# Gated sparsemax cross-attention followed by a capacity-limited mixture of experts

A Trainium2 kernel in raw Bass, and a series of changes to it. Each change is traced through the code, then its result is given.

The kernel normalises the input, builds queries on PE, and attends in chunks of 128 tokens for two batch halves `s`, each with three PSUM banks of scores `S[s]` and one bank `X[s]` for sums and transposes. In every step ACT takes the relu of the scores, PE sums it per head into `X[s]`, DVE's `newton` turns the sums into a threshold step, PE transposes it into `XT[s]`, DVE's `turned` copies it out, and PE's `move` shifts the scores. At a chunk's end PE forms the output and one more sum, and DVE reads that sum from `X[s]` to track how far each row is from 1; a longer `general` pass runs if the first has not converged. Counting semaphores such as `q.relu`, `q.sum`, `q.step`, `q.stc`, `q.x1` and `q.res` order the engines, some of them seeded so that chunk 0 passes. A second normalisation, routing and a two-matrix expert layer follow.

## The inputs

The reference program's inputs, by name, type and shape:

~~~text
x: float32 [2, 1024, 256]
ctx_1024: float32 [2, 77, 256]
g_xattn: float32 [1]
g_ffn: float32 [1]
L0_xattn_Wq: float32 [256, 256]
L0_xattn_bq: float32 [256]
L0_xattn_Wk: float32 [256, 256]
L0_xattn_bk: float32 [256]
L0_xattn_Wv: float32 [256, 256]
L0_xattn_bv: float32 [256]
L0_xattn_Wo: float32 [256, 256]
L0_xattn_bo: float32 [256]
L0_ffn_router_w: float32 [8, 256]
L0_ffn_w1: float32 [8, 256, 1024]
L0_ffn_b1: float32 [8, 1024]
L0_ffn_w2: float32 [8, 1024, 256]
L0_ffn_b2: float32 [8, 256]
~~~

## The kernel

This version passes the check below. Parts that the changes do not touch are left out, as marked.

~~~python
from contextlib import ExitStack
import numpy as np
import concourse.bass as bass
from concourse import mybir
ALU = mybir.AluOpType
ACT = mybir.ActivationFunctionType
F32 = mybir.dt.float32
BF16 = mybir.dt.bfloat16
FP16 = mybir.dt.float16
I32 = mybir.dt.int32
U32 = mybir.dt.uint32
AX_X = mybir.AxisListType.X
P = 128
B = 2
T = 1024
N = B * T
D = 256
DH = D // P
H = 16
HD = D // H
HH = H // DH
L = 77
E = 8
F = 1024
FT = F // P
CAP = -(-3 * N // (2 * E))
CT = CAP // P
NCH = N // P
CB = T // P
KT = -(-HH * L // P)
KW = KT * P
W = DH * KW
NT = DH * KT
EPS = 1e-5
PIECES = ((0, 4), (4, NT))
COARSE = 4
FINE = 2
GENERAL = 32
LIMIT = 1e-10
GUESS = (0.0497, -0.1, 0.22)
C_ID = 0
C_TRI = C_ID + P
C_ONE = C_TRI + P
C_HEAD = C_ONE + P
C_IND = C_HEAD + HH
C_IOTA = C_IND + NT * H
C_REV = C_IOTA + E
C_BASE = C_REV + E
C_ROW = C_BASE + E
C_ALL = C_ROW + 1
def constants():
    c = np.zeros((P, C_ALL), np.float32)
    neg = np.zeros((2 * H, W), np.float32)
    r = np.arange(P)
    c[:, C_ID:C_ID + P] = np.eye(P)
    c[:, C_TRI:C_TRI + P] = r[:, None] < r[None, :]
    c[:, C_ONE:C_ONE + P] = 1
    c[:, C_HEAD:C_HEAD + HH] = r[:, None] // HD == np.arange(HH)
    hk = np.arange(KW)
    head = np.where(hk < HH * L, hk // L, -1)
    sel = (np.arange(L)[:, None] == np.where(head >= 0, hk % L, -1)).astype(np.float32)
    for g in range(DH):
        hg = np.where(head >= 0, head + g * HH, -1)
        ind = hg.reshape(KT, P).T[:, :, None] == np.arange(H)
        c[:, C_IND + g * KT * H:C_IND + (g + 1) * KT * H] = ind.reshape(P, KT * H)
        neg[:, g * KW:(g + 1) * KW] = np.where(hg[None, :] == np.arange(2 * H)[:, None] % H, -1, 0)
    c[:, C_IOTA:C_IOTA + E] = np.arange(E)
    c[:, C_REV:C_REV + E] = E - np.arange(E)
    c[:, C_BASE:C_BASE + E] = np.arange(E) * CAP
    c[:, C_ROW] = E * CAP + r
    return {"cst": c, "sel": sel, "neg": neg}
class Link:
    def __init__(self, eng, sem):
        self.eng, self.sem, self.n, self.base = eng, sem, 0, 0
    def at(self, base):
        self.base, self.n = base, 0
    def __call__(self, ins):
        self.n += 1
        ins.then_inc(self.sem, 1)
        self.eng.wait_ge(self.sem, self.base + self.n)
def flamingo_layer(nc, x_d, ctx_d, gx_d, gf_d, wq_d, bq_d, wk_d, bk_d, wv_d, bv_d, wo_d, bo_d,
                   rw_d, w1_d, b1_d, w2_d, b2_d, cst_d, sel_d, neg_d, out_d):
    with ExitStack() as ctx:
        def sb(name, shape, dt=F32):
            return ctx.enter_context(nc.sbuf_tensor(name, shape, dt))
        def psum(name, shape, dt=F32):
            return ctx.enter_context(nc.psum_tensor(name, shape, dt))
        def sem(name):
            return ctx.enter_context(nc.semaphore(name))
        def sems(name, n=B):
            return [sem(f"{name}{i}") for i in range(n)]
        cst = sb("cst", [P, C_ALL])
        ident = cst[:, C_ID:C_ID + P]
        identb = sb("identb", [P, P], BF16)
        trib = sb("trib", [P, P], BF16)
        onesb = sb("onesb", [P, P], BF16)
# ... lines 97 to 99 left out
        indh = sb("indh", [P, NT, H], FP16)
        negb = sb("negb", [P, W], BF16)
        nega = sb("nega", [P, W], BF16)
        wq = sb("wq", [P, DH, D])
# ... lines 104 to 125 left out
        KB = sb("KB", [P, B, W])
        VB = sb("VB", [P, B, NT, P])
        x = sb("x", [P, NCH, D])
        x1 = sb("x1", [P, NCH, D])
        stats = sb("stats", [P, NCH, 6])
        mv = sb("mv", [P, NCH, 2])
        sd = sb("sd", [P, NCH])
        rs = sb("rs", [P, NCH])
# ... lines 134 to 170 left out
        buf_d = nc.dram_tensor("dispatch_rows", [E * CAP + P, D], F32).ap()
        eo_d = nc.dram_tensor("expert_rows", [E * CAP, D], F32).ap()
        S = [psum(f"S{s}", [P, 3 * 512]) for s in range(B)]
        X = [psum(f"X{s}", [P, 512]) for s in range(B)]
        XT = [X[s][0:2 * H, 64:128].bitcast(BF16) for s in range(B)]
        s_cst = sem("s_cst")
        s_x = sems("s_x", 4)
        s_wk = sem("s_wk")
        s_w = sem("s_w")
# ... lines 180 to 201 left out
        s_sd = sem("s_sd")
        s_var = sem("s_var")
        s_xn = sems("s_xn")
        s_xt = sems("s_xt")
# ... lines 206 to 237 left out
        class Attention:
            def __init__(self, name, steps):
                self.general, self.steps = name == "g", steps
                self.score = sems(name + "_score")
                self.relu = sems(name + "_relu")
# ... lines 243 to 245 left out
                self.stT = sems(name + "_stT")
                self.stc = sems(name + "_stc")
                self.fin = sems(name + "_fin")
                self.res = sems(name + "_res")
                self.o = sems(name + "_o")
                self.oc = sems(name + "_oc")
# ... lines 252 to 254 left out
                self.link = sem(name + "_link")
                self.SC = 2 * (steps + 1)
                self.MK = 2 * (steps - (not self.general))
                self.SM = steps + 1
            def masked(self, k):
                return self.general or k > 0
            def fine(self, k):
                return self.general or k >= COARSE
            def rows(self, k):
                return 2 * H if self.fine(k) else H
            def masks(self, k):
                return 2 * k if self.general else 2 * (k - 1)
            def loop(self, eng, body):
                if self.general:
                    with eng.Fori(0, self.steps) as k:
                        body(k)
                else:
                    for k in range(self.steps):
                        body(k)
        first = Attention("a", COARSE + FINE)
        general = Attention("g", GENERAL)
        def unless_converged(eng):
            eng.wait_ge(s_flag, 1)
            return eng.If(eng.value_load(flagi[0:1, 0:1], min_val=0, max_val=1) > 0)
        block = ctx.enter_context(nc.Block())
        halves = lambda w: w.rearrange("(k p) n -> p k n", p=P)
        one = lambda ap, n: ap.rearrange("(a n) -> a n", a=1)
        @block.sync
        def _(sp):
# ... lines 284 to 288 left out
            for k in range(4):
                sp.dma_start(x[:, 4 * k:4 * k + 4, :], x_v[:, 4 * k:4 * k + 4, :]).then_inc(s_x[k], 16)
            sp.dma_start(wq[:], halves(wq_d)).then_inc(s_w, 16)
            sp.dma_start(wo[:], halves(wo_d)).then_inc(s_w, 16)
# ... lines 293 to 297 left out
            def load_w1(e, s):
                sp.dma_start(w1[:, s], w1_d[bass.ds(e, 1)].rearrange("a (k p) f -> p (a k) f", p=P)).then_inc(s_w1[s], 16)
            def load_w2(e, s):
                sp.dma_start(w2[:, s], w2_d[bass.ds(e, 1)].rearrange("a (k p) d -> p (a k) d", p=P)).then_inc(s_w2[s], 16)
                sp.dma_start(b2b[:, s, :], b2_d[bass.ds(e, 1), :].to_broadcast([P, D])).then_inc(s_b2[s], 16)
            def load_rows(e, s):
                sp.dma_start(bufr[:, s], buf_d[bass.ds(e * CAP, CAP), :].rearrange("(c p) d -> p c d", p=P)).then_inc(s_buf[s], 16)
# ... lines 305 to 310 left out
            def store(e, s):
                sp.wait_ge(s_eoc, CT * (e + 2))
                sp.dma_start(eo_d[bass.ds(e * CAP, CAP), :].rearrange("(c p) d -> p c d", p=P), eo[:, s]).then_inc(s_eod[s], 16)
# ... lines 314 to 352 left out
        def _(act):
            for s in range(B):
                act.sem_inc(s_qc[s], 1)
                act.sem_inc(s_n2p[s], 1)
                for q in (first, general):
                    act.sem_inc(q.relu[s], q.SC)
            act.sem_inc(s_ge, FT)
# ... lines 360 to 377 left out
            nc.scalar.copy(vs[:].rearrange("l b d -> l (b d)"), S[1][0:L, 0:B * D]).then_inc(s_vs, 1)
            act.wait_ge(s_var, 1)
            nc.scalar.activation(sd[:], mv[:, :, 1], ACT.Sqrt, bias=eps[:, 0:1]).then_inc(s_sd, 1)
            def turned_input(i, s):
                act.wait_ge(s_xt[s], i + 2)
                nc.scalar.copy(xnT[:, s].rearrange("p k t -> p (k t)"), X[s][:, 0:D]).then_inc(s_xc[s], 1)
            def queries(i, s):
                act.wait_ge(s_qp[s], i + 1)
                nc.scalar.activation(qT[:, 0, bass.ds(i * P + T * s, P)], S[s][:, 0:P], ACT.Identity,
                                     bias=bqs[:, 0:1], scale=HD ** -0.5)
                nc.scalar.activation(qT[:, 1, bass.ds(i * P + T * s, P)], S[s][:, P:2 * P], ACT.Identity,
                                     bias=bqs[:, 1:2], scale=HD ** -0.5).then_inc(s_qc[s], 1)
# ... lines 390 to 397 left out
            def attend(q):
                def relu(i, s, k, out):
                    for n, (a, b) in enumerate(PIECES):
                        act.wait_ge(q.score[s], q.SC * i + 2 * k + n + 1)
                        nc.scalar.activation(out[:, s, a * P:b * P], S[s][:, a * P:b * P], ACT.Relu).then_inc(q.relu[s], 1)
                with act.Fori(0, CB) as i:
                    def step(k):
                        for s in range(B):
                            relu(i, s, k, r16)
                    q.loop(act, step)
                    for s in range(B):
                        relu(i, s, q.steps, r32)
                    for s in range(B):
                        act.wait_ge(q.o[s], i + 1)
                        nc.scalar.copy(oT[:, s].rearrange("p g t -> p (g t)"), S[s][:, 512:512 + D]).then_inc(q.oc[s], 1)
            attend(first)
            with unless_converged(act):
                attend(general)
            act.wait_ge(s_var, 2)
            nc.scalar.activation(sd[:], mv[:, :, 1], ACT.Sqrt, bias=eps[:, 0:1]).then_inc(s_sd, 1)
            with act.Fori(0, CB) as i:
                for s in range(B):
                    act.wait_ge(s_n2t[s], i + 2)
                    nc.scalar.copy(xnT[:, s].rearrange("p k t -> p (k t)"), X[s][:, 0:D]).then_inc(s_n2c[s], 1)
                    act.wait_ge(s_n2[s], i + 1)
                    nc.scalar.copy(x[:, bass.ds(i + CB * s, 1), :], xn[:, s:s + 1, :]).then_inc(s_n2p[s], 1)
            act.wait_ge(s_sh, 1)
            nc.scalar.activation(t3[:].rearrange("p c e -> p (c e)"), t3[:].rearrange("p c e -> p (c e)"), ACT.Exp).then_inc(s_ex, 1)
            with act.Fori(0, E) as e:
                for f in range(FT):
                    act.wait_ge(s_h, FT * e + f + 1)
                    nc.scalar.activation(hT[:, f, :], S[0][:, (f % 2) * 512:(f % 2) * 512 + CAP], ACT.Gelu,
                                         bias=b1T[:, bass.ds(FT * e + f, 1)]).then_inc(s_ge, 1)
        @block.vector
        def _(dve):
            for s in range(B):
                dve.sem_inc(s_lgc[s], 1)
                for q in (first, general):
                    dve.sem_inc(q.x1[s], 1)
                    dve.sem_inc(q.res[s], 1)
            dve.sem_inc(s_btc, DH)
            dve.sem_inc(s_eoc, CT)
            link = Link(dve, s_vl)
            nc.vector.memset(eps[:], EPS)
            nc.vector.memset(off[:], 0.0)
            nc.vector.memset(nega[:], 0.0)
            nc.vector.memset(negb[:], 0.0)
            link(nc.vector.memset(partsT[:], 0.0))
            dve.wait_ge(s_cst, 16)
            nc.vector.tensor_copy(identb[:], ident)
            nc.vector.tensor_copy(trib[:], cst[:, C_TRI:C_TRI + P])
            nc.vector.tensor_copy(onesb[:], cst[:, C_ONE:C_ONE + P])
            nc.vector.tensor_copy(indb[:], ind32)
            link(nc.vector.tensor_copy(indh[:], ind32))
            def norm_scales():
                for c in range(NCH):
                    ins = nc.vector.bn_aggr(mv[:, c, :], stats[:, c, :])
                ins.then_inc(s_var, 1)
            for k in range(4):
                dve.wait_ge(s_x[k], 16)
                for c in range(4 * k, 4 * k + 4):
                    ins = nc.vector.bn_stats(stats[:, c, :], x[:, c, :])
            link(ins)
            norm_scales()
            dve.wait_ge(s_smT, 1)
            nc.vector.tensor_copy(bcol[:], X[0][:, 0:4])
            nc.vector.tensor_copy(rwT[:].rearrange("p k e -> p (k e)"), X[0][:, 8:8 + DH * E])
            link(nc.vector.tensor_copy(b1T[:], X[0][:, 64:64 + E * FT]))
            nc.vector.tensor_scalar(bqs[:], bcol[:, 0:DH], HD ** -0.5, None, ALU.mult).then_inc(s_smc, 1)
            dve.wait_ge(s_kp, 1)
            for n in range(B * DH):
                b, g = divmod(n, DH)
                ins = nc.vector.tensor_scalar(kT[:, b, g, :], S[0][:, n * P:n * P + L], bcol[:, DH + g:DH + g + 1], None,
                                              ALU.add, ALU.add, accum_out=ksum[:, n:n + 1])
            link(ins)
            link(nc.vector.tensor_scalar(ksum[:], ksum[:], 1.0 / L, None, ALU.mult))
            for n in range(B * DH):
                b, g = divmod(n, DH)
                ins = nc.vector.tensor_scalar(kT[:, b, g, :], kT[:, b, g, :], ksum[:, n:n + 1], None, ALU.subtract)
            ins.then_inc(s_kc, 1)
            dve.wait_ge(s_kc, 1)
            dve.wait_ge(s_kb, 1)
            for n in range(B * DH):
                b, g = divmod(n, DH)
                nc.vector.tensor_tensor(KB[:, b, g * KW:g * KW + HH * L].rearrange("p (h l) -> p h l", h=HH),
                                        kT[:, b, g, :].unsqueeze(1).to_broadcast([P, HH, L]),
                                        cst[:, C_HEAD:C_HEAD + HH].unsqueeze(2).to_broadcast([P, HH, L]), ALU.mult)
            for g in range(DH):
                dve.wait_ge(s_sp, g + 1)
                for b in range(B):
                    ins = nc.vector.tensor_tensor(
                        VB[:, b, g * KT:(g + 1) * KT, :].rearrange("p t (h d) -> p t h d", d=HD),
                        S[g][:, 0:KT * D].rearrange("p (t b h d) -> p t b h d", b=B, d=HD, h=HH)[:, :, b],
                        ind32[:, g * KT:(g + 1) * KT, g * HH:(g + 1) * HH].unsqueeze(3).to_broadcast([P, KT, HH, HD]), ALU.mult)
            ins.then_inc(s_vc, 1)
            dve.wait_ge(s_tg, 1)
            nc.vector.tensor_scalar(bob[:], bob[:], tg[:, 0:1], None, ALU.mult).then_inc(s_bob, 1)
            dve.wait_ge(s_neg, 16)
            nc.vector.tensor_copy(negb[0:2 * H, :], neg32[:])
            link(nc.vector.tensor_copy(nega[0:H, :], neg32[0:H, :]))
            dve.wait_ge(s_sd, 1)
            link(nc.vector.reciprocal(rs[:], sd[:]))
            with dve.Fori(0, CB) as i:
                for s in range(B):
                    c = i + CB * s
                    dve.wait_ge(s_xt[s], i + 1)
                    nc.vector.tensor_scalar(xn[:, s:s + 1, :], x[:, bass.ds(c, 1), :], mv[:, bass.ds(c, 1), 0:1].squeeze(2),
                                            rs[:, bass.ds(c, 1)], ALU.subtract, ALU.mult).then_inc(s_xn[s], 1)
            def attend(q):
                link = Link(dve, q.link)
                fine_links, coarse_links, guess_links, end_links = 3, 2, 1, 2
                per_chunk = B * (end_links + (q.steps * fine_links if q.general else
                                              guess_links + (COARSE - 1) * coarse_links + FINE * fine_links))
                def mask(i, s, k, n):
                    if not q.masked(k):
                        return
                    cols = slice(PIECES[n][0] * P, PIECES[n][1] * P)
                    dve.wait_ge(q.relu[s], q.SC * (i + 1) + 2 * k + n + 1)
                    ins = nc.vector.tensor_scalar(msk[:, s, cols], r16[:, s, cols], 0.0, None, ALU.is_gt)
                    if q.fine(k):
                        ins = nc.vector.scalar_tensor_tensor(rlo[:, s, cols], S[s][:, cols], 0.0, r16[:, s, cols],
                                                             ALU.max, ALU.subtract)
                    ins.then_inc(q.mask[s], 1)
                def newton(i, s, k, before):
                    link.at(per_chunk * i + before)
                    dve.wait_ge(q.sum[s], q.SM * i + k + 1)
                    total, count = X[s][:, 0:H], X[s][:, H:2 * H]
                    if not q.masked(k):
                        link(nc.vector.tensor_scalar(step[:, s, :], total, GUESS[0], GUESS[1], ALU.mult, ALU.add))
                        nc.vector.tensor_scalar(parts[:, s, 0:H], step[:, s, :], GUESS[2], None, ALU.min).then_inc(q.step[s], 1)
                    else:
                        link(nc.vector.tensor_scalar(cnt[:, s, :], count, 1.0, None, ALU.max))
                        link(nc.vector.reciprocal(cnt[:, s, :], cnt[:, s, :]))
                        if not q.fine(k):
                            nc.vector.scalar_tensor_tensor(parts[:, s, 0:H], total, -1.0, cnt[:, s, :],
                                                           ALU.add, ALU.mult).then_inc(q.step[s], 1)
                        else:
                            nc.vector.scalar_tensor_tensor(parts[:, s, 0:H], total, -1.0, cnt[:, s, :], ALU.add, ALU.mult)
                            link(nc.vector.scalar_tensor_tensor(step[:, s, :], total, -1.0, cnt[:, s, :], ALU.add, ALU.mult))
                            nc.vector.tensor_tensor(parts[:, s, H:2 * H], step[:, s, :], parts[:, s, 0:H],
                                                    ALU.subtract).then_inc(q.step[s], 1)
                    return link.n
                def turned(i, s, k):
                    dve.wait_ge(q.stT[s], q.steps * i + k + 1)
                    nc.vector.tensor_copy(partsT[0:q.rows(k), s, :], XT[s][0:q.rows(k), :]).then_inc(q.stc[s], 1)
                with dve.Fori(0, CB) as i:
                    if q.general:
                        with dve.Fori(0, q.steps) as k:
                            for s in range(B):
                                mask(i, s, k, 0)
                                mask(i, s, k, 1)
                                assert newton(i, s, k, B * fine_links * k + fine_links * s) == fine_links
                                turned(i, s, k)
                        before = B * fine_links * q.steps
                    else:
                        before = 0
                        for k in range(q.steps):
                            for s in range(B):
                                mask(i, s, k, 1)
                                before += newton(i, s, k, before)
                                if (s, k) != (B - 1, q.steps - 1):
                                    mask(i, 1 - s, k + s, 0)
                                turned(i, s, k)
# ... lines 561 to 567 left out
                    for s in range(B):
                        c = i + CB * s
                        dve.wait_ge(q.y[s], i + 1)
                        if not q.general:
                            dve.wait_ge(s_xb, B * i + s + 1)
                        nc.vector.scalar_tensor_tensor(x1[:, bass.ds(c, 1), :], S[s][:, 1024:1024 + D].unsqueeze(1), tg[:, 0:1],
                                                       x[:, bass.ds(c, 1), :], ALU.mult, ALU.add).then_inc(q.x1[s], 1)
                    for s in range(B):
                        dve.wait_ge(q.sum[s], q.SM * (i + 1))
                        nc.vector.tensor_scalar(step[:, s, :], X[s][:, 0:H], -1.0, None, ALU.add).then_inc(q.res[s], 1)
                    for s in range(B):
                        c = i + CB * s
                        dve.wait_ge(q.x1[s], i + 2)
                        nc.vector.bn_stats(stats[:, bass.ds(c, 1), :].squeeze(1), x1[:, bass.ds(c, 1), :].squeeze(1)).then_inc(q.st, 1)
                    for s in range(B):
                        dve.wait_ge(q.res[s], i + 2)
                        link(nc.vector.tensor_tensor(rest[:, s, :], step[:, s, :], step[:, s, :], ALU.mult))
                        link(nc.vector.tensor_tensor(off[:, s, :], off[:, s, :], rest[:, s, :], ALU.max))
                    assert q.general or link.n + before == per_chunk
                dve.wait_ge(q.st, NCH)
            dve.wait_ge(s_zero, 32)
# ... lines 589 to 593 left out
            with unless_converged(dve):
                attend(general)
            norm_scales()
            dve.wait_ge(s_sd, 2)
            link(nc.vector.reciprocal(rs[:], sd[:]))
            def norm(i, s):
                c = i + CB * s
                dve.wait_ge(s_n2t[s], i + 1)
                dve.wait_ge(s_n2p[s], i + 1)
                nc.vector.tensor_scalar(xn[:, s:s + 1, :], x1[:, bass.ds(c, 1), :], mv[:, bass.ds(c, 1), 0:1].squeeze(2),
                                        rs[:, bass.ds(c, 1)], ALU.subtract, ALU.mult).then_inc(s_n2[s], 1)
            def logits(i, s):
                dve.wait_ge(s_lgp[s], i + 1)
                nc.vector.tensor_copy(lg[:, bass.ds(i + CB * s, 1), :], S[s][:, 0:E].unsqueeze(1)).then_inc(s_lgc[s], 1)
# ... lines 608 to 660 left out
        def _(pe):
            mm = nc.tensor.matmul
            def acc(out, lhsT, rhs, first):
                return mm(out, lhsT, rhs, start=first, stop=True, skip_group_check=True)
            for s in range(B):
                pe.sem_inc(s_xt[s], 1)
# ... lines 667 to 677 left out
                nc.tensor.transpose(X[0][:, 8 + k * E:8 + (k + 1) * E], rw[:, k * P:(k + 1) * P], ident[0:E, 0:E])
            nc.tensor.transpose(X[0][:, 64:64 + E * FT], b1r[:], ident[0:E * FT, 0:E * FT]).then_inc(s_smT, 1)
            pe.wait_ge(s_cxc, 1)
            pe.wait_ge(s_wk, 16)
            for n in range(B * DH):
                b, g = divmod(n, DH)
                for k in range(DH):
                    last = mm(S[0][:, n * P:n * P + L], wk[:, k, g * P:(g + 1) * P], cxT[:, b, k, :], start=k == 0, stop=k == DH - 1)
            last.then_inc(s_kp, 1)
            pe.wait_ge(s_w, 48)
            for b in range(B):
                out = S[1][0:L, b * D:(b + 1) * D]
                for k in range(DH):
                    mm(out, cxT[:, b, k, :], wv[:, k, :], start=k == 0, stop=False)
                last = mm(out, ones_row[:, 0:L], bvr[:], start=False, stop=True)
            last.then_inc(s_vp, 1)
            pe.wait_ge(s_kc, 1)
            pe.wait_ge(s_vs, 1)
            pe.wait_ge(s_sel, 16)
            for g in range(DH):
                for t in range(KT):
                    last = mm(S[g][:, t * D:(t + 1) * D].rearrange("p (b c) -> p b c", b=B), sel[:, t * P:(t + 1) * P],
                              vs[:, :, g * P:(g + 1) * P], start=True, stop=True)
                last.then_inc(s_sp, 1)
            pe.wait_ge(s_smc, 1)
            pe.wait_ge(s_vc, 1)
            def turn_input(i, s):
                pe.wait_ge(s_xn[s], i + 1)
                for k in range(DH):
                    last = nc.tensor.transpose(X[s][:, k * P:(k + 1) * P], xn[:, s, k * P:(k + 1) * P], ident)
                last.then_inc(s_xt[s], 1)
            def queries(i, s):
                pe.wait_ge(s_xc[s], i + 1)
                pe.wait_ge(s_qc[s], i + 1)
                for g in range(DH):
                    for k in range(DH):
                        last = mm(S[s][:, g * P:(g + 1) * P], wq[:, k, g * P:(g + 1) * P], xnT[:, s, k, :],
                                  start=k == 0, stop=k == DH - 1)
                last.then_inc(s_qp[s], 1)
            for s in range(B):
                turn_input(0, s)
            with pe.Fori(0, CB - 1) as i:
                for s in range(B):
                    queries(i, s)
                    turn_input(i + 1, s)
            for s in range(B):
                queries(CB - 1, s)
            for s in range(B):
                pe.wait_ge(s_qc[s], CB + 1)
            def attend(q):
                def scores(i, s):
                    pe.wait_ge(q.relu[s], q.SC * (i + 1))
                    pe.wait_ge(q.x1[s], i + 1)
                    for a, b in PIECES:
                        for t in range(a, b):
                            last = acc(S[s][:, t * P:(t + 1) * P], KB[:, s, t * P:(t + 1) * P],
                                       qT[:, t // KT, bass.ds(i * P + T * s, P)], t % 4 == 0)
                        last.then_inc(q.score[s], 1)
                def add(out, s, part, ind, n, first=False):
                    for t in range(*PIECES[n]):
                        last = acc(out, part[:, s, t * P:(t + 1) * P], ind[:, t, :], first and t == 0)
                    return last
                def sums(i, s, k):
                    if q.general or k == 0:
                        pe.wait_ge(q.res[s], i + 1)
                    for n in range(2):
                        pe.wait_ge(q.relu[s], q.SC * (i + 1) + 2 * k + n + 1)
                        last = add(X[s][:, 0:H], s, r16, indb, n, n == 0)
                        if q.masked(k):
                            pe.wait_ge(q.mask[s], q.MK * i + q.masks(k) + n + 1)
                            last = add(X[s][:, H:2 * H], s, msk, indb, n)
                        if q.fine(k):
                            last = add(X[s][:, 0:H], s, rlo, indh, n)
                    last.then_inc(q.sum[s], 1)
                def result_sums(i, s):
                    pe.wait_ge(q.fin[s], 2 * i + 2)
                    for n in range(2):
                        add(X[s][:, 0:H], s, r16, indb, n, n == 0)
                        last = add(X[s][:, 0:H], s, rlo, indh, n)
                    last.then_inc(q.sum[s], 1)
                def turn(i, s, k):
                    pe.wait_ge(q.step[s], q.steps * i + k + 1)
                    nc.tensor.transpose(XT[s][0:q.rows(k), :], parts[:, s, 0:q.rows(k)], identb[:]).then_inc(q.stT[s], 1)
                def move(i, s, k):
                    neg = negb if q.fine(k) else nega
                    pe.wait_ge(q.stc[s], q.steps * i + k + 1)
                    for a, b in PIECES:
                        for t in range(a, b):
                            last = acc(S[s][:, t * P:(t + 1) * P], neg[:, t * P:(t + 1) * P], partsT[:, s, :], False)
                        last.then_inc(q.score[s], 1)
                def keep_warm(s, k, n):
                    if q.general or k == 0:
                        return
                    for _ in range(n):
                        mm(X[s][:, 128:512], identb[:], negb[:, 0:512 - 128], start=True, stop=True)
                with pe.Fori(0, CB) as i:
                    for s in range(B):
                        scores(i, s)
                    def step(k):
                        sums(i, 0, k)
                        keep_warm(1, k, 4)
                        turn(i, 0, k)
                        sums(i, 1, k)
                        move(i, 0, k)
                        keep_warm(0, k, 3)
                        turn(i, 1, k)
                        move(i, 1, k)
                    q.loop(pe, step)
                    for s in range(B):
                        pe.wait_ge(q.relu[s], q.SC * (i + 2))
                        for t in range(NT):
                            g = t // KT
                            last = acc(S[s][:, 512 + g * P:512 + (g + 1) * P], VB[:, s, t, :], r32[:, s, t * P:(t + 1) * P], t == 0)
                        last.then_inc(q.o[s], 1)
                    for s in range(B):
                        result_sums(i, s)
                    for s in range(B):
                        pe.wait_ge(q.oc[s], i + 1)
                        for g in range(DH):
                            last = mm(S[s][:, 1024:1024 + D], oT[:, s, g, :], wo[:, g, :], start=g == 0, stop=g == DH - 1)
                        last.then_inc(q.y[s], 1)
                for s in range(B):
                    pe.wait_ge(q.x1[s], CB + 1)
                    pe.wait_ge(q.res[s], CB + 1)
            attend(first)
            pe.wait_ge(s_flp, 1)
            mm(X[0][:, 0:1], cst[:, C_ONE:C_ONE + P], flag[:, 1:2], start=True, stop=True).then_inc(s_fls, 1)
            with unless_converged(pe):
                attend(general)
            def turn_normed(i, s):
                pe.wait_ge(s_n2[s], i + 1)
                for k in range(DH):
                    last = nc.tensor.transpose(X[s][:, k * P:(k + 1) * P], xn[:, s, k * P:(k + 1) * P], ident)
                last.then_inc(s_n2t[s], 1)
            def logits(i, s):
                pe.wait_ge(s_n2c[s], i + 1)
                pe.wait_ge(s_lgc[s], i + 1)
                for k in range(DH):
                    last = mm(S[s][:, 0:E], xnT[:, s, k, :], rwT[:, k, :], start=k == 0, stop=k == DH - 1)
                last.then_inc(s_lgp[s], 1)
            for s in range(B):
                turn_normed(0, s)
            with pe.Fori(0, CB - 1) as i:
                for s in range(B):
                    logits(i, s)
                    turn_normed(i + 1, s)
            for s in range(B):
                logits(CB - 1, s)
            pe.wait_ge(s_ohb, 1)
            for s in range(B):
                pe.wait_ge(s_lgc[s], CB + 1)
            acc(X[0][:, 0:NCH * E], trib[:], ohb[:].rearrange("p c e -> p (c e)"), True)
            for c in range(1, NCH):
                last = acc(X[0][:, c * E:NCH * E].rearrange("p (c e) -> p c e", e=E), onesb[:],
                           ohb[:, c - 1:c, :].to_broadcast([P, NCH - c, E]), False)
            last.then_inc(s_pos, 1)
            pe.wait_ge(s_idx, 1)
            def turn_rows(i, s):
                pe.wait_ge(s_buf[s], 16 * i + 16)
                pe.wait_ge(s_btc, DH * (2 * i + s + 1))
                for k in range(DH):
                    for t in range(CT):
                        last = nc.tensor.transpose(X[k][:, t * P:(t + 1) * P], bufr[:, s, t, k * P:(k + 1) * P], ident)
                last.then_inc(s_bt, 1)
            def up(i, s, f):
# ... lines 843 to 850 left out
                for k in range(DH):
                    last = mm(S[0][:, (f % 2) * 512:(f % 2) * 512 + CAP], w1[:, s, k, f * P:(f + 1) * P], bufT[:, s, k, :],
                              start=k == 0, stop=k == DH - 1)
                last.then_inc(s_h, 1)
            def down(i, s, f):
                e = 2 * i + s
                if f == 0:
                    pe.wait_ge(s_w2[s], 16 * i + 16)
                    pe.wait_ge(s_eoc, CT * (e + 1))
                pe.wait_ge(s_ge, FT * (e + 1) + f + 1)
                for t in range(CT):
                    last = mm(S[1][:, 512 * t:512 * t + D], hT[:, f, t * P:(t + 1) * P], w2[:, s, f, :],
                              start=f == 0, stop=f == FT - 1)
                    if f == FT - 1:
                        last.then_inc(s_eo, 1)
            def expert(i, s, more):
                up(i, s, 0)
                for f in range(1, FT):
                    up(i, s, f)
                    down(i, s, f - 1)
                if more:
                    turn_rows(i + s, 1 - s)
                down(i, s, FT - 1)
            turn_rows(0, 0)
            with pe.Fori(0, E // 2 - 1) as i:
                for s in range(2):
                    expert(i, s, True)
            expert(E // 2 - 1, 0, True)
            expert(E // 2 - 1, 1, False)
_INPUTS = {
# ... lines 881 to 885 left out
def kernel(**inputs):
# ... lines 887 to 897 left out
    for name, a in arrays.items():
        args.append(nc.dram_tensor(name, a.shape, mybir.dt.from_np(a.dtype), kind="ExternalInput").ap())
    args.append(nc.dram_tensor("out_dram", (N, D), F32, kind="ExternalOutput").ap())
    flamingo_layer(nc, *args)
    r = run_bass_kernel_spmd(nc, [arrays], core_ids=[0])
    return r.results[0]["out_dram"].reshape(B, T, D)
~~~

## The check

Each version is built for the chip and then run in the instruction-level simulator with its race detector on. The run must end, and the outputs must be finite and agree with the reference within bounds. A version can fail by a data race (a PSUM bank conflict among them), a semaphore race, a deadlock, NaN or inf, wrong values, a read of memory that it has not written, or a refusal by the build. The simulator fills memory that was never written with NaN and refuses most reads of bytes that still belong to an earlier tile.

## Change 1, to the kernel above

~~~diff
--- before.py
+++ after.py
@@ -728,6 +728,7 @@
                 def scores(i, s):
                     pe.wait_ge(q.relu[s], q.SC * (i + 1))
                     pe.wait_ge(q.x1[s], i + 1)
+                    pe.wait_ge(q.res[s], i + 1)
                     for a, b in PIECES:
                         for t in range(a, b):
                             last = acc(S[s][:, t * P:(t + 1) * P], KB[:, s, t * P:(t + 1) * P],
@@ -738,8 +739,6 @@
                         last = acc(out, part[:, s, t * P:(t + 1) * P], ind[:, t, :], first and t == 0)
                     return last
                 def sums(i, s, k):
-                    if q.general or k == 0:
-                        pe.wait_ge(q.res[s], i + 1)
                     for n in range(2):
                         pe.wait_ge(q.relu[s], q.SC * (i + 1) + 2 * k + n + 1)
                         last = add(X[s][:, 0:H], s, r16, indb, n, n == 0)
@@ -765,9 +764,7 @@
                         for t in range(a, b):
                             last = acc(S[s][:, t * P:(t + 1) * P], neg[:, t * P:(t + 1) * P], partsT[:, s, :], False)
                         last.then_inc(q.score[s], 1)
-                def keep_warm(s, k, n):
-                    if q.general or k == 0:
-                        return
+                def keep_warm(s, n):
                     for _ in range(n):
                         mm(X[s][:, 128:512], identb[:], negb[:, 0:512 - 128], start=True, stop=True)
                 with pe.Fori(0, CB) as i:
@@ -775,11 +772,11 @@
                         scores(i, s)
                     def step(k):
                         sums(i, 0, k)
-                        keep_warm(1, k, 4)
+                        keep_warm(1, 1)
                         turn(i, 0, k)
                         sums(i, 1, k)
                         move(i, 0, k)
-                        keep_warm(0, k, 3)
+                        keep_warm(0, 1)
                         turn(i, 1, k)
                         move(i, 1, k)
                     q.loop(pe, step)
~~~

The change moves the wait on `q.res` from `sums` to `scores` and issues one `keep_warm` matmul per call at every step, the first and the general ones included. Two things are to be checked: whether every DVE read of `X[s]` is finished before `keep_warm` writes that bank, and whether the `q.res[s]` count awaited in `scores` is reachable from work PE has already issued.

DVE reads `X[s]` in `newton`, in `turned` as `XT[s]`, and in the result read that raises `q.res[s]`. `keep_warm(0, 1)` follows `move(i, 0, k)`, which waited for `q.stc[0]` at `q.steps * i + k + 1`. `turned(i, 0, k)` raises that count, behind `newton(i, 0, k)` in VectorE's strict FIFO queue. For k of 1 or more, `keep_warm(1, 1)` follows `move(i, 1, k - 1)` and its wait on `q.stc[1]`. At k = 0 the last DVE read of `X[1]` is the result read of chunk i - 1, and `scores(i, 1)` has waited for `q.res[1]` at i + 1. No read of either bank is open.

`dve.sem_inc(q.res[s], 1)` seeds 1 and each chunk adds 1, so `scores(i, s)` needs the result read of chunk i - 1. That read waits for `q.sum[s]` at `q.SM * i`. Six `sums` and one `result_sums` make 7 per chunk for `first`; 32 and 1 make 33 for `general`. PE issued all of these, and the `q.y` products, before `scores(i, s)`, so the count arrives.

Verdict: it passes the check.

Result: the version passed the check.

## Change 2, to the kernel above

This one passes the check and is taken as given; a later change starts from it.

~~~diff
--- before.py
+++ after.py
@@ -37,6 +37,7 @@
 FINE = 2
 GENERAL = 32
 LIMIT = 1e-10
+FILL = 2
 GUESS = (0.0497, -0.1, 0.22)
 C_ID = 0
 C_TRI = C_ID + P
@@ -449,21 +450,15 @@
             nc.vector.tensor_copy(onesb[:], cst[:, C_ONE:C_ONE + P])
             nc.vector.tensor_copy(indb[:], ind32)
             link(nc.vector.tensor_copy(indh[:], ind32))
-            def norm_scales():
-                for c in range(NCH):
-                    ins = nc.vector.bn_aggr(mv[:, c, :], stats[:, c, :])
-                ins.then_inc(s_var, 1)
-            for k in range(4):
-                dve.wait_ge(s_x[k], 16)
-                for c in range(4 * k, 4 * k + 4):
-                    ins = nc.vector.bn_stats(stats[:, c, :], x[:, c, :])
-            link(ins)
-            norm_scales()
             dve.wait_ge(s_smT, 1)
             nc.vector.tensor_copy(bcol[:], X[0][:, 0:4])
             nc.vector.tensor_copy(rwT[:].rearrange("p k e -> p (k e)"), X[0][:, 8:8 + DH * E])
             link(nc.vector.tensor_copy(b1T[:], X[0][:, 64:64 + E * FT]))
             nc.vector.tensor_scalar(bqs[:], bcol[:, 0:DH], HD ** -0.5, None, ALU.mult).then_inc(s_smc, 1)
+            def norm_scales():
+                for c in range(NCH):
+                    ins = nc.vector.bn_aggr(mv[:, c, :], stats[:, c, :])
+                ins.then_inc(s_var, 1)
             dve.wait_ge(s_kp, 1)
             for n in range(B * DH):
                 b, g = divmod(n, DH)
@@ -490,6 +485,12 @@
                         S[g][:, 0:KT * D].rearrange("p (t b h d) -> p t b h d", b=B, d=HD, h=HH)[:, :, b],
                         ind32[:, g * KT:(g + 1) * KT, g * HH:(g + 1) * HH].unsqueeze(3).to_broadcast([P, KT, HH, HD]), ALU.mult)
             ins.then_inc(s_vc, 1)
+            for k in range(4):
+                dve.wait_ge(s_x[k], 16)
+                for c in range(4 * k, 4 * k + 4):
+                    ins = nc.vector.bn_stats(stats[:, c, :], x[:, c, :])
+            link(ins)
+            norm_scales()
             dve.wait_ge(s_tg, 1)
             nc.vector.tensor_scalar(bob[:], bob[:], tg[:, 0:1], None, ALU.mult).then_inc(s_bob, 1)
             dve.wait_ge(s_neg, 16)
@@ -759,29 +760,22 @@
                     pe.wait_ge(q.step[s], q.steps * i + k + 1)
                     nc.tensor.transpose(XT[s][0:q.rows(k), :], parts[:, s, 0:q.rows(k)], identb[:]).then_inc(q.stT[s], 1)
                 def move(i, s, k):
+                    pe.wait_ge(q.stc[s], q.steps * i + k + 1)
                     neg = negb if q.fine(k) else nega
-                    pe.wait_ge(q.stc[s], q.steps * i + k + 1)
                     for a, b in PIECES:
                         for t in range(a, b):
                             last = acc(S[s][:, t * P:(t + 1) * P], neg[:, t * P:(t + 1) * P], partsT[:, s, :], False)
                         last.then_inc(q.score[s], 1)
-                def keep_warm(s, k, n):
-                    if q.general or k == 0:
-                        return
-                    for _ in range(n):
-                        mm(X[s][:, 128:512], identb[:], negb[:, 0:512 - 128], start=True, stop=True)
+                    for _ in range(FILL):
+                        mm(X[s][:, 128:512], identb[:], negb[:, 0:384], start=True, stop=True)
                 with pe.Fori(0, CB) as i:
                     for s in range(B):
                         scores(i, s)
                     def step(k):
-                        sums(i, 0, k)
-                        keep_warm(1, k, 4)
-                        turn(i, 0, k)
-                        sums(i, 1, k)
-                        move(i, 0, k)
-                        keep_warm(0, k, 3)
-                        turn(i, 1, k)
-                        move(i, 1, k)
+                        for s in range(B):
+                            sums(i, s, k)
+                            turn(i, s, k)
+                            move(i, s, k)
                     q.loop(pe, step)
                     for s in range(B):
                         pe.wait_ge(q.relu[s], q.SC * (i + 2))
~~~

## Change 3, on top of change 1

~~~diff
--- before.py
+++ after.py
@@ -728,7 +728,6 @@
                 def scores(i, s):
                     pe.wait_ge(q.relu[s], q.SC * (i + 1))
                     pe.wait_ge(q.x1[s], i + 1)
-                    pe.wait_ge(q.res[s], i + 1)
                     for a, b in PIECES:
                         for t in range(a, b):
                             last = acc(S[s][:, t * P:(t + 1) * P], KB[:, s, t * P:(t + 1) * P],
@@ -739,6 +738,8 @@
                         last = acc(out, part[:, s, t * P:(t + 1) * P], ind[:, t, :], first and t == 0)
                     return last
                 def sums(i, s, k):
+                    if q.general or k == 0:
+                        pe.wait_ge(q.res[s], i + 1)
                     for n in range(2):
                         pe.wait_ge(q.relu[s], q.SC * (i + 1) + 2 * k + n + 1)
                         last = add(X[s][:, 0:H], s, r16, indb, n, n == 0)
~~~

The change returns the wait on `q.res` from `scores` to `sums`, while `keep_warm` still issues its matmul at every step. Two things are to be checked: whether DVE's read of `X[1]` into `step` is finished before `keep_warm(1, 1)` writes that bank at the first step of a chunk, and whether `keep_warm(0, 1)` follows every DVE read of `X[0]`.

DVE closes a chunk with the two updates that raise `q.x1`, then the result reads of `X[0][:, 0:H]` and `X[1][:, 0:H]` into `step`, which raise `q.res[0]` and then `q.res[1]`. In chunk 1, `scores` waits for `q.x1[s]` at 2, which precedes both result reads. `sums(1, 0, 0)` waits for `q.res[0]` at 2, which covers `X[0]` alone. `keep_warm(1, 1)` is next, and the wait for `q.res[1]` stands behind it, in `sums(1, 1, 0)`. PE can therefore write `X[1][:, 128:512]` while DVE still reads `X[1][:, 0:H]`. `X[1]` is 512 fp32 columns, one bank; the Trainium skill, page "PSUM — Partial Sum Buffer", states that a TensorE write and a VectorE read of one bank and quadrant collide even at disjoint columns.

`keep_warm(0, 1)` follows `move(i, 0, k)`, whose wait on `q.stc[0]` covers `turned(i, 0, k)` and the earlier reads of `X[0]`. That place holds. The unordered pair is the write and the read of `X[1]` at the first step of chunk 1.

Verdict: it fails with a data race.

Result: the version failed with a data race.

~~~text
PsumBankConflict: PSUM bank conflict (core 0): PE WRITE(X1) and the earlier DVE READ(X1) both use PSUM bank 7, partitions 0-31, and nothing orders them: the earlier instruction is DVE instruction #173 and engine PE is only synchronized with DVE instructions through #172. Two engines may not access one 2048-byte PSUM bank within the same 32-partition quadrant at the same time, reads included and whether or not their bytes overlap (here partitions 0-127 on DVE and 0-127 on PE): the bank is one single-ported RAM per partition and the hardware does not arbitrate. On trn2 the NEFF runs to completion and NRT reports TRAINIUM_NC_ERROR_TYPE_PSUM_COLLISION (NRT_EXEC_COMPLETED_WITH_ERR, code 1004), a colliding read can return corrupted data and a colliding Activation or DVE write is mostly dropped; measured for every pairing of a PE write, an Activation read or write and a DVE read or write in one block, clean across quadrants and across banks. Order the two with a semaphore wait, or put them on different banks. (neuron-cc's scheduler fences such pairs, in a pass concourse does not run; Tile serializes the accesses to each PSUM bank.)
[cut]
~~~

## Change 4, on top of change 2

~~~diff
--- before.py
+++ after.py
@@ -766,8 +766,9 @@
                         for t in range(a, b):
                             last = acc(S[s][:, t * P:(t + 1) * P], neg[:, t * P:(t + 1) * P], partsT[:, s, :], False)
                         last.then_inc(q.score[s], 1)
-                    for _ in range(FILL):
-                        mm(X[s][:, 128:512], identb[:], negb[:, 0:384], start=True, stop=True)
+                def keep_warm(s, n):
+                    for _ in range(n):
+                        mm(X[s][:, 128:512], identb[:], negb[:, 0:512 - 128], start=True, stop=True)
                 with pe.Fori(0, CB) as i:
                     for s in range(B):
                         scores(i, s)
~~~

The change takes the `FILL` matmuls out of `move` and defines a `keep_warm` function that `step` does not call. Two things are to be checked: whether the sums in `X[s]` start from cleared written-bits without the fill's `start=True`, and whether the order of `sums`, `turn` and `move` is still covered by `q.step` and `q.stc`.

`sums` calls `add(X[s][:, 0:H], s, r16, indb, n, n == 0)`, and `add` passes `first and t == 0`, so the product at n = 0, t = 0 has `start=True`. Its output spans 128 partitions; by the Trainium skill, page "PSUM — Partial Sum Buffer", it clears the written-bits of the whole bank on all four quadrants. Nine further `r16` products add in columns 0 to 16. The first `msk` product meets clear bits in columns 16 to 32 and overwrites, nine add, and `rlo` adds to the total. `result_sums` opens with the same flag, so neither sum needs the fill.

`newton` raises `q.step[s]` once per step, after reading `X[s]`, and `turn` waits for `q.steps * i + k + 1` before writing `XT[s]`. `turned` raises `q.stc[s]` once per step, and `move` awaits the same count before the next `sums` or `result_sums` follows. The mask between `newton` and `turned` is fed by a `move` issued earlier. `sums(i, s, 0)` also awaits `q.res[s]`. Every hand-over of the bank is covered.

Verdict: it passes the check.

Result: the version passed the check.

## Change 5, on top of change 1

~~~diff
--- before.py
+++ after.py
@@ -728,7 +728,6 @@
                 def scores(i, s):
                     pe.wait_ge(q.relu[s], q.SC * (i + 1))
                     pe.wait_ge(q.x1[s], i + 1)
-                    pe.wait_ge(q.res[s], i + 1)
                     for a, b in PIECES:
                         for t in range(a, b):
                             last = acc(S[s][:, t * P:(t + 1) * P], KB[:, s, t * P:(t + 1) * P],
@@ -739,6 +738,8 @@
                         last = acc(out, part[:, s, t * P:(t + 1) * P], ind[:, t, :], first and t == 0)
                     return last
                 def sums(i, s, k):
+                    if q.general or k == 0:
+                        pe.wait_ge(q.res[s], i + 1)
                     for n in range(2):
                         pe.wait_ge(q.relu[s], q.SC * (i + 1) + 2 * k + n + 1)
                         last = add(X[s][:, 0:H], s, r16, indb, n, n == 0)
@@ -772,11 +773,11 @@
                         scores(i, s)
                     def step(k):
                         sums(i, 0, k)
-                        keep_warm(1, 1)
+                        keep_warm(1, 0)
                         turn(i, 0, k)
                         sums(i, 1, k)
                         move(i, 0, k)
-                        keep_warm(0, 1)
+                        keep_warm(0, 0)
                         turn(i, 1, k)
                         move(i, 1, k)
                     q.loop(pe, step)
~~~

The change returns the wait on `q.res` from `scores` to `sums` and gives both `keep_warm` calls a count of zero. Two things are to be checked: whether any PE write to `X[s]` can precede the `q.res[s]` wait while DVE still reads the result sums, and whether the accumulations in `X[s]` are right without the `keep_warm` matmuls.

On PE, `scores` and `move` write `S[s]`, while `sums`, `turn` and `result_sums` write `X[s]`; `range(0)` issues no `keep_warm` matmul. The first write to `X[s]` in chunk i is `sums(i, s, 0)`, which opens with `pe.wait_ge(q.res[s], i + 1)`. The seed gives 1 and each result read adds 1, so the read of chunk i - 1 has ended. That read waits for `q.sum[s]` at `q.SM * i`, which PE's seven increments per chunk of `first` supply, or 33 in `general`. Inside the chunk `turn` awaits `q.step[s]`, and the next `sums` or `result_sums` follows a `move` that awaited `q.stc[s]`. No write overtakes a DVE read.

In each sum the product at n = 0, t = 0 carries `start=True` over 128 partitions and clears the bank's written-bits. The remaining `r16` products add in columns 0 to 16; the first `msk` product overwrites columns 16 to 32, and the others add. `result_sums` has its own `start=True`. The `keep_warm` matmuls wrote columns 128 to 512, which neither sum uses, so the sums are right.

Verdict: it passes the check.

Result: the version passed the check.

## Change 6, on top of change 1

~~~diff
--- before.py
+++ after.py
@@ -490,6 +490,12 @@
                         S[g][:, 0:KT * D].rearrange("p (t b h d) -> p t b h d", b=B, d=HD, h=HH)[:, :, b],
                         ind32[:, g * KT:(g + 1) * KT, g * HH:(g + 1) * HH].unsqueeze(3).to_broadcast([P, KT, HH, HD]), ALU.mult)
             ins.then_inc(s_vc, 1)
+            for k in range(4):
+                dve.wait_ge(s_x[k], 16)
+                for c in range(4 * k, 4 * k + 4):
+                    ins = nc.vector.bn_stats(stats[:, c, :], x[:, c, :])
+            link(ins)
+            norm_scales()
             dve.wait_ge(s_tg, 1)
             nc.vector.tensor_scalar(bob[:], bob[:], tg[:, 0:1], None, ALU.mult).then_inc(s_bob, 1)
             dve.wait_ge(s_neg, 16)
@@ -772,7 +778,7 @@
                         scores(i, s)
                     def step(k):
                         sums(i, 0, k)
-                        keep_warm(1, 1)
+                        keep_warm(1, 2)
                         turn(i, 0, k)
                         sums(i, 1, k)
                         move(i, 0, k)
~~~

The change adds a second pass of `bn_stats` and `norm_scales` after the `VB` products and raises the first `keep_warm` count to two. Two things are to be checked: whether each ACT wait on `s_var` still stands for the `norm_scales` pass whose `mv` it reads, and whether the longer `keep_warm(1, 2)` writes `X[1]` only after DVE's reads of it.

The first `norm_scales()` raises `s_var` to 1, and behind `act.wait_ge(s_var, 1)` ACT takes `ACT.Sqrt` of `mv[:, :, 1]` and raises `s_sd`. DVE meanwhile reaches the `VB` products. Through `s_sp`, and PE's wait on `s_vs`, it knows that ACT finished the `vs` copy, which ACT issues just before that `ACT.Sqrt`. The added pass waits for `s_x[k]` at 16, long reached, and for its own link, then runs `nc.vector.bn_aggr(mv[:, c, :], stats[:, c, :])`. `dve.wait_ge(s_sd, 1)` stands further down. DVE can therefore write `mv` while ACT still reads it. The pass also raises `s_var` to 2, so `act.wait_ge(s_var, 2)` no longer stands for the pass after attention; that second fault lies beyond attention and is reached later.

`keep_warm(1, 2)` at k = 0 follows the wait of `scores(i, 1)` for `q.res[1]`, and at later steps `move(i, 1, k - 1)` and its wait for `q.stc[1]`, so `X[1]` has no open DVE read. The race is on `mv`, in the setup.

Verdict: it fails with a data race.

Result: the version failed with a data race.

~~~text
RaceCondition: Single-core race (core 0)
WRITE(mv) without proper synchronization with prior op READ(mv) which is Activation instruction #16, but this WRITE is only synchronized with Activation instructions through #15.
Prior Instruction I-330 : ACT Activation wait:S[s_var]>=1 out=[dt.float32@sd_set:[[16, 128], [1, 16]]] in=[dt.float32@mv_set+1:[[32, 128], [2, 16]], dt.float32@eps_set:[[1, 128], [1, 1]], 1, 0] func=ActivationFunctionType.Sqrt  update:S[s_sd]++1
Current Instruction I-776 : DVE BNStatsAggregate wait:S[s_vl]>=7 out=[dt.float32@mv_set:[[32, 128], [1, 2]]] in=[dt.float32@stats_set:[[96, 128], [1, 6]]] 
Prior Instruction Traceback:
  File 
~~~

## Change 7, on top of change 5

~~~diff
--- before.py
+++ after.py
@@ -37,6 +37,7 @@
 FINE = 2
 GENERAL = 32
 LIMIT = 1e-10
+FILL = (2, 0)
 GUESS = (0.0497, -0.1, 0.22)
 C_ID = 0
 C_TRI = C_ID + P
@@ -759,25 +760,22 @@
                     pe.wait_ge(q.step[s], q.steps * i + k + 1)
                     nc.tensor.transpose(XT[s][0:q.rows(k), :], parts[:, s, 0:q.rows(k)], identb[:]).then_inc(q.stT[s], 1)
                 def move(i, s, k):
+                    pe.wait_ge(q.stc[s], q.steps * i + k + 1)
                     neg = negb if q.fine(k) else nega
-                    pe.wait_ge(q.stc[s], q.steps * i + k + 1)
                     for a, b in PIECES:
                         for t in range(a, b):
                             last = acc(S[s][:, t * P:(t + 1) * P], neg[:, t * P:(t + 1) * P], partsT[:, s, :], False)
                         last.then_inc(q.score[s], 1)
-                def keep_warm(s, n):
-                    for _ in range(n):
-                        mm(X[s][:, 128:512], identb[:], negb[:, 0:512 - 128], start=True, stop=True)
+                    for _ in range(FILL[s]):
+                        mm(X[s][:, 128:512], identb[:], negb[:, 0:384], start=True, stop=True)
                 with pe.Fori(0, CB) as i:
                     for s in range(B):
                         scores(i, s)
                     def step(k):
                         sums(i, 0, k)
-                        keep_warm(1, 0)
                         turn(i, 0, k)
                         sums(i, 1, k)
                         move(i, 0, k)
-                        keep_warm(0, 0)
                         turn(i, 1, k)
                         move(i, 1, k)
                     q.loop(pe, step)
~~~

The change replaces `keep_warm` with fill matmuls at the end of `move`, two for half 0 and none for half 1, and moves the `q.stc` wait up one line. Two things are to be checked: whether DVE has finished reading `X[0]`, `XT[0]` included, when the fill writes that bank, and whether no live sum in `X[0]` needs the written-bits that the fill's `start=True` clears.

A step on PE runs `sums(i, 0, k)`, `turn(i, 0, k)`, `sums(i, 1, k)`, then `move(i, 0, k)`. That `move` opens with the wait for `q.stc[0]` at `q.steps * i + k + 1`, raised when `turned(i, 0, k)` has copied `XT[0]`. `newton` read the sums before raising `q.step[0]`, which `turn(i, 0, k)` awaited, and `sums(i, 0, 0)` awaited `q.res[0]` for the result read of chunk i - 1. DVE's next read of `X[0]` waits for `q.sum[0]`, raised by a later `sums` or by `result_sums`. The two fill matmuls meet no open read, and `FILL[1]` of 0 issues none on `X[1]`.

The fill writes columns 128 to 512 and clears the bank's written-bits. By then the sums in columns 0 to 32 have been read, and columns 64 to 128 are in `partsT`. `sums(i, 1, k)` accumulates in `X[1]`, another bank, and `move` adds without `start` in `S[0]`, whose bits the fill does not touch. The next product into `X[0]` opens `sums(i, 0, k + 1)` or `result_sums(i, 0)` with `start=True`. No live sum loses bits.

Verdict: it passes the check.

Result: the version passed the check.

## Change 8, on top of change 1

~~~diff
--- before.py
+++ after.py
@@ -728,7 +728,6 @@
                 def scores(i, s):
                     pe.wait_ge(q.relu[s], q.SC * (i + 1))
                     pe.wait_ge(q.x1[s], i + 1)
-                    pe.wait_ge(q.res[s], i + 1)
                     for a, b in PIECES:
                         for t in range(a, b):
                             last = acc(S[s][:, t * P:(t + 1) * P], KB[:, s, t * P:(t + 1) * P],
@@ -766,17 +765,17 @@
                         last.then_inc(q.score[s], 1)
                 def keep_warm(s, n):
                     for _ in range(n):
-                        mm(X[s][:, 128:512], identb[:], negb[:, 0:512 - 128], start=True, stop=True)
+                        mm(X[s][:, 256:512], identb[:], negb[:, 0:512 - 256], start=True, stop=True)
                 with pe.Fori(0, CB) as i:
                     for s in range(B):
                         scores(i, s)
                     def step(k):
                         sums(i, 0, k)
-                        keep_warm(1, 1)
+                        keep_warm(1, 2)
                         turn(i, 0, k)
                         sums(i, 1, k)
                         move(i, 0, k)
-                        keep_warm(0, 1)
+                        keep_warm(0, 2)
                         turn(i, 1, k)
                         move(i, 1, k)
                     q.loop(pe, step)
~~~

The change deletes the wait on `q.res` from `scores` and makes each `keep_warm` call issue two matmuls over columns 256 to 512. Two things are to be checked: whether the `keep_warm` matmuls write `X[s]` only when DVE has no read of that bank outstanding, and whether some remaining wait orders DVE's result read of `X[s]` before the next chunk's first `sums`.

`keep_warm(0, 2)` follows `move(i, 0, k)` and its wait on `q.stc[0]`; for k of 1 or more `keep_warm(1, 2)` follows `move(i, 1, k - 1)`. At k = 0 of chunk 1 it follows `scores`, which waits for `q.x1[1]`, raised before DVE's result read of `X[1]`. Columns 256 to 512 share that bank with columns 0 to 16, so the write can meet the read. That is a fault, but PE issues `sums(1, 0, 0)` ahead of it.

DVE closes chunk 0 by raising `q.x1[0]` and `q.x1[1]`, then reads `X[0][:, 0:H]` into `step` and raises `q.res[0]`. In chunk 1 `scores(1, 0)` waits for `q.relu[0]` at 28 and `q.x1[0]` at 2. `sums(1, 0, 0)` opens with the wait for `q.relu[0]` at 29, which ACT raises after waiting on `q.score[0]`, a PE count. These waits reach DVE only up to `q.x1`. The first product, with `start=True`, overwrites `X[0][:, 0:H]` while DVE may still be reading those columns: an unordered access to bank `X[0]`.

Verdict: it fails with a data race.

Result: the version failed with a data race.

~~~text
PsumBankConflict: PSUM bank conflict (core 0): PE WRITE(X0) and the earlier DVE READ(X0) both use PSUM bank 6, partitions 0-31, and nothing orders them: the earlier instruction is DVE instruction #172 and engine PE is only synchronized with DVE instructions through #171. Two engines may not access one 2048-byte PSUM bank within the same 32-partition quadrant at the same time, reads included and whether or not their bytes overlap (here partitions 0-127 on DVE and 0-127 on PE): the bank is one single-ported RAM per partition and the hardware does not arbitrate. On trn2 the NEFF runs to completion and NRT reports TRAINIUM_NC_ERROR_TYPE_PSUM_COLLISION (NRT_EXEC_COMPLETED_WITH_ERR, code 1004), a colliding read can return corrupted data and a colliding Activation or DVE write is mostly dropped; measured for every pairing of a PE write, an Activation read or write and a DVE read or write in one block, clean across quadrants and across banks. Order the two with a semaphore wait, or put them on different banks. (neuron-cc's scheduler fences such pairs, in a pass concourse does not run; Tile serializes the accesses to each PSUM bank.)
[cut]
~~~
